# A change to a kernel

A Trainium2 kernel in raw Bass. Each change is traced through the code before it is run; then its result is given, and at the end why.

## The inputs

From the reference program:

~~~python
kernel_name = 'mk_conv_attn_hybrid_d4_conv_nchw256_r2_f30335'
~~~

The reference program's inputs, by name, type and shape:

~~~text
x: float32 [8, 128, 32, 32]
L0_conv_offset_w: float32 [18, 128, 3, 3]
L0_conv_offset_b: float32 [18]
L0_conv_weight: float32 [128, 128, 3, 3]
L0_conv_bias: float32 [128]
L1_conv_Wq: float32 [16, 128]
L1_conv_bq: float32 [16]
L1_conv_Wk: float32 [16, 128]
L1_conv_bk: float32 [16]
L1_conv_Wv: float32 [128, 128]
L1_conv_bv: float32 [128]
L1_conv_Wo: float32 [128, 128]
L1_conv_bo: float32 [128]
L2_attn_Wq: float32 [128, 128]
L2_attn_bq: float32 [128]
L2_attn_Wk: float32 [128, 128]
L2_attn_bk: float32 [128]
L2_attn_Wv: float32 [128, 128]
L2_attn_bv: float32 [128]
L2_ffn_gate_w: float32 [128, 8]
L2_ffn_gate_b: float32 [8]
L2_ffn_W1: float32 [8, 128, 256]
L2_ffn_b1: float32 [8, 256]
L2_ffn_W2: float32 [8, 256, 128]
L2_ffn_b2: float32 [8, 128]
L3_attn_W_qkv: float32 [384, 128]
L3_attn_b_qkv: float32 [384]
L3_attn_kln_w: float32 [16, 1, 8]
L3_attn_kln_b: float32 [16, 1, 8]
L3_attn_vln_w: float32 [16, 1, 8]
L3_attn_vln_b: float32 [16, 1, 8]
L3_attn_W_proj: float32 [128, 128]
L3_attn_b_proj: float32 [128]
L3_ffn_gate_w: float32 [128, 8]
L3_ffn_gate_b: float32 [8]
L3_ffn_W1: float32 [8, 128, 256]
L3_ffn_b1: float32 [8, 256]
L3_ffn_W2: float32 [8, 256, 128]
L3_ffn_b2: float32 [8, 128]
~~~

## The kernel

This version passes the check below. Parts that the changes do not touch are left out, as marked.

~~~python
from contextlib import ExitStack
import concourse.bass as bass
from concourse import mybir
F32 = mybir.dt.float32
BF16 = mybir.dt.bfloat16
ALU = mybir.AluOpType
ACT = mybir.ActivationFunctionType
AX = mybir.AxisListType
P = 128
B = 8
HW = 32
N = HW * HW
NT = N // P
C = 128
TAPS = 9
NOFF = 2 * TAPS
D1 = C // 8
E = 8
HID = 256
HC = HID // P
HEADC = 8
SLOTS = 2
ROWS = P // HW
GN_EPS, LN_EPS, HEAD_EPS = 1e-5, 1e-5, 1e-5
TOEP = N + (NT - 1) * P
REACH = 2
WIDE = 256
# ... lines 28 to 31 left out
def far_pieces(k):
    out = []
    for c, lo, hi in near_pieces(k):
        for a, b in ((0, lo), (hi, N)):
            while a < b:
                out.append((c, a, min(b, a + WIDE)))
                a += WIDE
    return out
NEAR = [(k, *p) for k in range(TAPS) for p in near_pieces(k)]
FAR = [(k, *p) for k in range(TAPS) for p in far_pieces(k)]
RING = 8
SPREAD_X, SPREAD_Y = 0, 2
BODIES = B // SLOTS
STEPS = 17
def paced(steps, **pauses):
    out = []
    for step in range(steps):
        out += [None] * pauses.get(f"s{step}", 0) + [step]
    return out
START_PLACES = dict(
    pe={1: 4, 3: 9, 7: 15, 8: 17, 15: 30},
    dve={0: 1, 2: 7, 4: 12, 6: 14, 8: 19, 9: 21, 10: 23, 11: 25, 13: 28, 16: 34},
    act={12: 30, 13: 31}, pool={5: 12})
MID0_PLACES = dict(
    pe={1: 3, 3: 8, 7: 15, 11: 16, 15: 22, 19: 23, 23: 28, 25: 29},
    dve={0: 0, 2: 6, 4: 11, 6: 13, 24: 32, 26: 33},
    act={10: 20, 14: 21, 18: 27, 22: 28}, pool={5: 11})
MID0_ATTENTION_PACE = paced(27, s1=1, s3=1, s7=3)
MID1_PACE = paced(27, s10=1, s11=5)
GATING_ATTENTION_PACE = paced(18, s2=2, s3=5, s10=1, s12=5, s14=1)
GATING_EXPERTS_PACE = paced(18, s0=2, s2=3, s3=5, s10=2, s12=6, s14=2)
BETWEEN_PACE = paced(48, s2=0, s3=3, s18=1, s20=3, s32=0, s33=3, s42=2)
NEXT_START_PACE = [None] * 6 + paced(17, s1=2, s3=2, s7=4, s15=6)
def placed(places):
    at = {n: step for step, n in places.items()}
    return [at.get(n) for n in range(max(at) + 1)]
def woven(work, pace):
    def side(i, n):
        if n < len(pace) and pace[n] is not None:
            work(i, pace[n])
    return side
def layout():
    early = dict(ident=(P, P), grp=(P, P), kvmask=(P, P), base=(NOFF, N), yneg=(P, NT), xneg=(P, 1),
                 offw=(C, 3 * 96), offb=(NOFF, 1), isy=(NOFF, 1), ones=(NOFF, P), w0=(C, TAPS * C), b0=(C, 1),
                 wq1=(C, D1), wk1=(C, D1), bq1=(D1, 1), bk1=(D1, 1), wv1=(C, C), bv1=(P, C), wo1=(C, C), bo1=(P, C),
                 wkv3=(C, 2 * C), bkv3=(P, 2 * C))
    late = dict(wq2=(C, C), wk2=(C, C), bq2=(C, 1), bk2=(C, 1), wv2=(C, C), bv2=(P, C), toep=(P, TOEP),
                low=(P, E * E),
                wq3=(C, C), bq3=(C, 1), lnw3=(P, 2 * C), lnb3=(P, 2 * C),
                wp3=(C, C), bp3=(P, C))
    for f in "ab":
        late.update({"gw" + f: (C, E), "gb" + f: (P, E), "w1" + f: (C, E * HID), "b1" + f: (P, E * HC),
                     "w2" + f: (P, E * HC * C), "b2" + f: (NT * E, NT * C)})
    return early, late
def columns(part):
    at, out = 0, {}
    for name, (p, n) in part.items():
        out[name] = (at, p, n)
        at += n
    return out, at
def build(nc, x, sel_in, early_in, late_in, out):
    early, late = layout()
    ecols, en = columns(early)
    lcols, ln = columns(late)
    with ExitStack() as ctx:
        def sb(name, shape, dt=F32):
            return ctx.enter_context(nc.sbuf_tensor(name, shape, dt))
        sems = {}
        def sem(name):
            if name not in sems:
                sems[name] = ctx.enter_context(nc.semaphore(name))
            return sems[name]
        early_sb, late_sb = sb("early_sb", [P, en]), sb("late_sb", [P, ln])
        def const(name):
            tile, cols = (early_sb, ecols) if name in ecols else (late_sb, lcols)
            at, p, n = cols[name]
            return tile[0:p, at:at + n]
        ident, grp = const("ident"), const("grp")
        sel = sb("sel_sb", [96, NOFF * P], BF16)
        xc = [sb(f"xc{s}", [P, N]) for s in range(SLOTS)]
        tok = [xc[s][:, :].rearrange("p (a b) -> p a b", a=NT) for s in range(SLOTS)]
        xrows = [sb(f"xrows{s}", [P, N + 2 * HW]) for s in range(SLOTS)]
        xn = [xrows[s][:, HW:HW + N] for s in range(SLOTS)]
        tn = [sb(f"tn{s}", [P, NT, C]) for s in range(SLOTS)]
        tnT = [sb(f"tnT{s}", [P, N]) for s in range(SLOTS)]
        qT = [sb(f"qT{s}", [P, N]) for s in range(SLOTS)]
        kT = [sb(f"kT{s}", [P, N]) for s in range(SLOTS)]
        ximg = [k[:, :] for k in kT]
        vt = [sb(f"vt{s}", [P, NT, C]) for s in range(SLOTS)]
        hx = [tn[s][:].rearrange("p a b -> p (a b)") for s in range(SLOTS)]
        offs = [sb(f"offs{s}", [96, N], BF16) for s in range(SLOTS)]
        big = sb("big", [P, NT * TAPS * C])
        z = big[:, :].rearrange("p (c k o) -> p c k o", c=NT, k=TAPS)
        kv = [big[:, 2 * N * s:2 * N * (s + 1)] for s in range(SLOTS)]
        hid = [big[:, (4 + r) * N:(5 + r) * N] for r in range(4)]
        prob = sb("prob", [P, 3 * N])
        pr = [prob[:, r * N:(r + 1) * N] for r in range(3)]
        pos, rest = prob[0:NOFF, 0:N], prob[0:NOFF, N:2 * N]
        dist = sb("dist", [P, 2 * RING * WIDE])
        ay = [dist[:, r * WIDE:(r + 1) * WIDE] for r in range(RING)]
        hat = [dist[:, (RING + r) * WIDE:(RING + r + 1) * WIDE] for r in range(RING)]
        offcut = [[tnT[s][0:NOFF, n * N // 2:(n + 1) * N // 2].bitcast(BF16) for n in range(2)] for s in range(SLOTS)]
        dymax = sb("dymax", [NOFF, 1])
        dyok = sb("dyok", [NOFF, P])
        isfar = [sb(f"isfar{s}", [1, 1], mybir.dt.int32) for s in range(SLOTS)]
        prT = [dist[:, r * N:(r + 1) * N].rearrange("p (a b) -> p a b", a=NT) for r in range(2)]
        mhalf = sb("mhalf", [P, NT])
# ... lines 139 to 149 left out
        gsum = [sb(f"gsum{s}", [P, NT]) for s in range(SLOTS)]
        cw = [sb(f"cw{s}", [P, NT, E]) for s in range(SLOTS)]
        cwT = [sb(f"cwT{s}", [NT * E, P]) for s in range(SLOTS)]
        bqs = sb("bqs", [P, 1])
        hm = [sb(f"hm{s}", [P, NT * 32]) for s in range(SLOTS)]
        kvm = [sb(f"kvm{s}", [P, P]) for s in range(SLOTS)]
        xo = [q[:, :] for q in qT]
        pair = [ctx.enter_context(nc.psum_tensor(f"pair{i}", [P, N], F32)) for i in range(4)]
        BANKS = ("0", "1", "2", "3a", "3b")
        p3 = {"3a": pair[3][:, 0:512], "3b": pair[3][:, 512:1024]}
        def released(ins, bank):
            return ins.then_inc(sem("free" + bank), 1)
        def mid0_bank(s, n):
            return ("3a", "3b")[n % 2] if s == 0 else "3b"
        def at(i, s, k, c):
            return i * (SLOTS * k) + (s * k + c)
        def at4(i, inst, k, c):
            return i * (4 * k) + (inst * k + c)
        UNITS = E * HC
        block = ctx.enter_context(nc.Block())
        @block.sync
        def _(sp):
            sp.dma_start(early_sb[:, :], early_in).then_inc(sem("early_loaded"), 16)
            sp.dma_start(sel[:, :], sel_in).then_inc(sem("early_loaded"), 16)
            with sp.Fori(0, BODIES) as i:
# ... lines 175 to 179 left out
        def _(pool):
# ... lines 181 to 185 left out
            def rsqrt(i, s, which, width):
                pool.wait_ge(sem(which + "_var"), at(i, s, 1, 1))
                pool.tensor_tensor(rstd[s][:, 0:width], var[s][:, 0:width], mhalf[:, 0:width],
                                   ALU.pow).then_inc(sem(which + "_rstd"), 1)
            def sampling(i, s, side):
                for n in range(1, len(NEAR), 2):
                    k, c, lo, hi = NEAR[n]
                    pool.wait_ge(sem("y_hats"), at(i, s, len(NEAR) // 2, n // 2 + 1))
                    pool.wait_ge(sem("hat_used"), at(i, s, len(NEAR), n + 1))
                    pool.tensor_tensor(hat[n % RING][:, 0:hi - lo], ay[n % RING][:, 0:hi - lo], hx[k % 2][:, lo:hi],
                                       ALU.mult).then_inc(sem("odd_hat_ready"), 1)
                    side(i, n // 2)
            def start(i, s, step):
                if step == 5:
                    rsqrt(i, s, "gn0", 1)
            def mid0(i, s, step):
                if step == 5:
                    rsqrt(i, s, "gn1", 1)
# ... lines 204 to 224 left out
        def _(pe):
# ... lines 226 to 228 left out
            def claim(bank):
                uses[bank] += 1
                pe.wait_ge(sem("free" + bank), now[0] * totals[bank] + uses[bank])
            def group(i, s, which, c):
                pe.wait_ge(sem(which + "_stat"), at(i, s, 2, c + 1))
                claim("3b")
                pe.matmul(p3["3b"][:, 0:1], grp, gst[s][:, c:c + 1], start=True, stop=True)\
                    .then_inc(sem(which + "_group"), 1)
            def half_product(i, bank, w, src, h, m, done):
                claim(bank)
                pe.matmul(p3[bank][0:m, :], w, src[:, h * 512:(h + 1) * 512], start=True, stop=True)\
                    .then_inc(sem(done), 1)
            def half_tiles(i, bank, src, w, h, done):
                claim(bank)
                for j in range(4):
                    t0 = (4 * h + j) * P
                    last = pe.matmul(p3[bank][:, j * P:(j + 1) * P], src[:, t0:t0 + P], w, start=True, stop=True)
                last.then_inc(sem(done), 1)
            def half_T(i, bank, src, h, done):
                claim(bank)
                for j in range(4):
                    last = pe.transpose(p3[bank][:, j * P:(j + 1) * P], src[:, 4 * h + j, :], ident)
                last.then_inc(sem(done), 1)
            def start(i, s, step):
                if step in (1, 3):
                    group(i, s, "gn0", step // 2)
                elif step in (7, 8):
# ... lines 256 to 260 left out
                    for ky in range(3):
                        last = pe.matmul(p3[bank][0:96, :], const("offw")[:, ky * 96:(ky + 1) * 96],
                                         xrows[s][:, HW * ky + 512 * h:HW * ky + 512 * h + 512],
                                         start=(ky == 0), stop=(ky == 2))
                    last.then_inc(sem("off_ready"), 1)
                elif step == 15:
                    pe.wait_ge(sem("dy_checked"), at(i, s, 1, 1))
                    claim("3a")
                    pe.matmul(p3["3a"][:, 0:1], dyok[:, :], const("ones")[:, 0:1], start=True, stop=True)\
                        .then_inc(sem("dy_count"), 1)
            def mid0(i, s, step):
                if step in (1, 3):
                    group(i, s, "gn1", step // 2)
                elif step in (7, 11, 15, 19):
                    n = (step - 7) // 4
                    if n == 0:
                        pe.wait_ge(sem("gn1_xn"), at(i, s, 1, 1))
                    half_product(i, mid0_bank(s, n), const(("wq1", "wk1")[n // 2]), xn[s], n % 2, D1, "proj1")
                elif step in (23, 25):
                    h = (step - 23) // 2
                    half_tiles(i, mid0_bank(s, h), xn[s], const("wv1"), h, "v1")
            def mid1(i, s, step):
                if step in (0, 2):
                    if step == 0:
                        pe.wait_ge(sem("o_kept"), at4(i, s, NT, NT))
                    half_T(i, "3b", tn[s], step // 2, "att1_T")
                elif step in (4, 6):
                    h = (step - 4) // 2
                    pe.wait_ge(sem("y1_kept"), at(i, s, 2, h + 1))
                    claim("3b")
                    for j in range(4):
                        t0 = (4 * h + j) * P
                        pe.matmul(p3["3b"][:, j * P:(j + 1) * P], xn[s][:, t0:t0 + P], const("wo1"), start=True, stop=False)
                        last = pe.matmul(p3["3b"][:, j * P:(j + 1) * P], xc[s][:, t0:t0 + P], ident, start=False, stop=True)
                    last.then_inc(sem("tok1"), 1)
                elif step in (11, 13):
                    if step == 11:
                        pe.wait_ge(sem("ln2_tn"), at(i, s, 1, 1))
                    half_T(i, "3b", tn[s], (step - 11) // 2, "ln2_T")
                elif step in (15, 17, 19, 21):
                    n = (step - 15) // 2
                    if n == 0:
                        pe.wait_ge(sem("ln2_tnT"), at(i, s, 2, 2))
                    half_product(i, "3b", const(("wq2", "wk2")[n // 2]), tnT[s], n % 2, C, "proj2")
                elif step in (23, 25):
                    half_tiles(i, "3b", tnT[s], const("wv2"), (step - 23) // 2, "v2")
            def gating(i, s, inst, which, f, step):
                if step in (3, 5):
                    if step == 3:
                        pe.wait_ge(sem(which + "_tn"), at(i, s, 1, 1))
                    half_T(i, "3b", tn[s], (step - 3) // 2, which + "_T")
                elif step == 7:
                    pe.wait_ge(sem(which + "_tnT"), at(i, s, 2, 2))
                    claim("3b")
                    for j in range(NT):
                        last = pe.matmul(p3["3b"][:, j * E:(j + 1) * E], tnT[s][:, j * P:(j + 1) * P], const("gw" + f),
                                         start=True, stop=True)
                    last.then_inc(sem("gate"), 1)
                elif step == 12:
                    pe.wait_ge(sem("cw"), at4(i, inst, 1, 1))
                    claim("3b")
                    pe.matmul(p3["3b"][0:NT * E, 0:P], cw[s][:, :, :].rearrange("p a b -> p (a b)"), ident,
                              start=True, stop=True).then_inc(sem("cw_T"), 1)
                elif step in (14, 16):
                    h = (step - 14) // 2
                    pe.wait_ge(sem("cwT_kept"), at4(i, inst, 1, 1))
                    claim("3b")
                    for j in range(4):
                        c0 = (4 * h + j) * C
                        last = pe.matmul(p3["3b"][:, j * P:(j + 1) * P], cwT[s][:, :], const("b2" + f)[:, c0:c0 + C],
                                         start=True, stop=True)
                    last.then_inc(sem("bias2"), 1)
            def layer3(i, s, step):
                if step in (3, 5):
# ... lines 335 to 341 left out
                elif step in (8, 10, 11, 12):
# ... lines 343 to 345 left out
                    for j in range(2):
                        t0 = (2 * g + j) * P
                        last = pe.matmul(p3[bank][:, j * 256:(j + 1) * 256], tnT[s][:, t0:t0 + P], const("wkv3"),
                                         start=True, stop=True)
                    last.then_inc(sem("kv3"), 1)
                elif step == 20:
                    kvs = kv[s].rearrange("p (a b) -> p a b", a=NT)
                    pe.wait_ge(sem("kv3_normed"), at(i, s, 1, 1))
                    claim("3a")
                    for j in range(NT):
                        last = pe.matmul(p3["3a"][:, 0:P], kvs[:, j, 0:C], kvs[:, j, C:2 * C],
                                         start=(j == 0), stop=(j == NT - 1))
                    last.then_inc(sem("state3"), 1)
                elif step in (22, 23):
                    if step == 22:
# ... lines 361 to 367 left out
            def between1(i, s, step):
                if step < 30:
                    layer3(i, s, step)
                else:
                    gating(i, s, 2 + s, "lnf3", "b", step - 30)
# ... lines 373 to 377 left out
            def chunks(i, s):
                for g in range(3 * NT):
                    c, third = divmod(g, 3)
                    bank = ("3a", "3b")[g % 2]
                    claim(bank)
                    pe.matmul(p3[bank][:, 0:384], xn[s][:, c * P:(c + 1) * P],
                              const("w0")[:, third * 384:(third + 1) * 384], start=True, stop=True)\
                        .then_inc(sem("z_ready"), 1)
            def sampling(i, s, side):
                pe.wait_ge(sem("offs_split"), at(i, s, 3, 3))
                def spread(k, bank):
# ... lines 389 to 395 left out
                def spread_row(bank, r):
# ... lines 397 to 399 left out
                    return last
                def sample(n, k, c, lo, hi, who, opened, final):
                    for a, b in ((lo, min(hi, 512)), (max(lo, 512), hi)):
                        if a < b:
# ... lines 404 to 406 left out
                            opened.add(bank)
                    last.then_inc(sem(who + "hat_used"), 1)
                spread(0, 1)
                spread(0, 2)
# ... lines 411 to 413 left out
                for n, (k, c, lo, hi) in enumerate(NEAR):
# ... lines 415 to 418 left out
                        pe.wait_ge(sem("odd_hat_ready"), at(i, s, len(NEAR) // 2, n // 2 + 1) + RING // 2)
                    if n == len(NEAR) - 1:
                        pe.wait_ge(sem("far_known"), at(i, s, 1, 1))
                    sample(n, k, c, lo, hi, "", opened, k == TAPS - 1)
                    if n % 2:
                        side(i, n // 2)
                flag = pe.value_load(isfar[s][0:1, 0:1], min_val=0, max_val=1)
                with pe.If(flag > 0):
                    first = {k: min(n for n, p in enumerate(FAR) if p[0] == k) for k in range(TAPS)}
                    for n, (k, c, lo, hi) in enumerate(FAR):
                        if n == 0:
                            for bank in (1, 2):
                                pe.wait_ge(sem(f"free{bank}"), now[0] * totals[str(bank)] + uses[str(bank)] + 1)
                            spread_far(0)
                        if k + 1 < TAPS and n == first[k + 1] - RING:
                            spread_far(k + 1)
                        pe.wait_ge(sem("far_hat_ready"), at(i, s, len(FAR), n + 1))
                        sample(n, k, c, lo, hi, "far_", opened, True)
                with pe.Else():
                    pe.drain().then_inc(sem("far_spread"), 2 * TAPS)
                    pe.drain().then_inc(sem("far_hat_used"), len(FAR))
            def attention(i, s, inst, rows, side):
                if inst < 2:
                    pe.wait_ge(sem("qk1_kept"), at(i, s, 4, 4))
                    pe.wait_ge(sem("v1_kept"), at(i, s, 2, 2))
                else:
                    pe.wait_ge(sem("qk2_kept"), at(i, s, 4, 4))
                    pe.wait_ge(sem("v2_kept"), at(i, s, 2, 2))
                for j in range(NT + 3):
                    if j < NT:
                        claim(str(j % 2))
                        for h in range(2):
                            last = pe.matmul(pair[j % 2][:, h * 512:(h + 1) * 512], qT[s][0:rows, j * P:(j + 1) * P],
                                             kT[s][0:rows, h * 512:(h + 1) * 512], start=True, stop=True)
                        last.then_inc(sem("energy"), 1)
                    side(i, 3 * j)
                    if 2 <= j < NT + 2:
                        jj = j - 2
                        if inst < 2:
                            pe.wait_ge(sem("prob_exp"), at4(i, inst, NT, jj + 1))
                        else:
                            pe.wait_ge(sem("prob_biased"), at(i, s, NT, jj + 1))
                        claim("2")
                        for m in range(NT):
                            last = pe.transpose(pair[2][:, m * P:(m + 1) * P], pr[jj % 3][:, m * P:(m + 1) * P], ident)
                        last.then_inc(sem("prob_T"), 1)
                    side(i, 3 * j + 1)
                    if j >= 3:
                        jj = j - 3
                        pe.wait_ge(sem("probT_kept"), at4(i, inst, NT, jj + 1))
                        claim("3a")
                        for m in range(NT):
                            last = pe.matmul(p3["3a"][:, 0:P], prT[jj % 2][:, m, :], vt[s][:, m, :],
                                             start=(m == 0), stop=(m == NT - 1))
                        last.then_inc(sem("pv"), 1)
                    side(i, 3 * j + 2)
            def experts(i, s, inst, which, f, side):
                pe.wait_ge(sem(which + "_tnT"), at(i, s, 2, 2))
                def hidden(u, h):
                    if h == 0:
                        claim(str(u % 2))
                    last = pe.matmul(pair[u % 2][:, h * 512:(h + 1) * 512], const("w1" + f)[:, u * P:(u + 1) * P],
                                     tnT[s][:, h * 512:(h + 1) * 512], start=True, stop=True)
                    if h:
                        last.then_inc(sem("hidden"), 1)
                for u in range(HC):
                    for h in range(2):
                        hidden(u, h)
                for e in range(E):
                    for n in range(4):
                        if e + 1 < E:
                            hidden(HC * (e + 1) + n // 2, n % 2)
                        side(i, 8 * e + n)
                    pe.wait_ge(sem("gelu"), at4(i, inst, UNITS, HC * (e + 1)))
                    claim("2")
                    for n in range(4):
                        for j in (2 * n, 2 * n + 1):
                            for h in range(HC):
                                w = (e * HC + h) * C
                                last = pe.matmul(pair[2][:, j * P:(j + 1) * P], hid[(HC * e + h) % 4][:, j * P:(j + 1) * P],
                                                 const("w2" + f)[:, w:w + C], start=(h == 0), stop=(h == HC - 1))
                        if n % 2:
                            last.then_inc(sem("expert"), 1)
                        side(i, 8 * e + 4 + n)
            def body(i, more):
                chunks(i, 0)
                sampling(i, 0, woven(lambda i, n: start(i, 1, n), placed(START_PLACES["pe"])))
                chunks(i, 1)
                sampling(i, 1, woven(lambda i, n: mid0(i, 0, n), placed(MID0_PLACES["pe"])))
                attention(i, 0, 0, D1, woven(lambda i, n: mid0(i, 1, n), MID0_ATTENTION_PACE))
                pe.wait_ge(sem("late_loaded"), 16)
                attention(i, 1, 1, D1, woven(lambda i, n: mid1(i, 0, n), MID1_PACE))
                attention(i, 0, 2, C, woven(lambda i, n: mid1(i, 1, n), MID1_PACE))
                attention(i, 1, 3, C, woven(lambda i, n: gating(i, 0, 0, "lnf2", "a", n), GATING_ATTENTION_PACE))
                experts(i, 0, 0, "lnf2", "a", woven(lambda i, n: gating(i, 1, 1, "lnf2", "a", n), GATING_EXPERTS_PACE))
                experts(i, 1, 1, "lnf2", "a", woven(lambda i, n: between1(i, 0, n), BETWEEN_PACE))
                experts(i, 0, 2, "lnf3", "b", woven(lambda i, n: between1(i, 1, n), BETWEEN_PACE))
                next_start = woven(lambda i, n: start(i + 1, 0, n), NEXT_START_PACE)
                def last_side(i, n):
                    if n < 4:
                        finish(i, 0, n)
                    elif more:
                        next_start(i, n)
                experts(i, 1, 3, "lnf3", "b", last_side)
                for step in range(2):
                    finish(i, 1, step)
# ... lines 525 to 528 left out
            with pe.Fori(0, BODIES - 1) as i:
                now[0] = i
                body(i, True)
            assert all(uses[b] - before[b] == totals[b] for b in BANKS), {b: uses[b] - before[b] for b in BANKS}
            uses.update(before)
# ... lines 534 to 536 left out
        def _(act):
            def half_out(i, s, bank, dst, h, ready, value, done, **kw):
                act.wait_ge(sem(ready), value)
                out = dst[:, h * 512:(h + 1) * 512]
                released(act.activation(out, p3[bank][0:dst.shape[0], :], ACT.Identity if kw else ACT.Copy, **kw), bank)
                act.drain().then_inc(sem(done), 1)
            def start(i, s, step):
                if step in (12, 13):
                    part = step - 11
                    act.wait_ge(sem("offs_cut"), at(i, s, 2, part))
                    act.activation(offs[s][32 * part:32 * part + NOFF, :], offcut[s][part - 1], ACT.Copy)\
                        .then_inc(sem("offs_split"), 1)
            def mid0(i, s, step):
                if step in (10, 14, 18, 22):
                    n = (step - 10) // 4
                    dst = (qT, kT)[n // 2][s][0:D1, :]
                    half_out(i, s, mid0_bank(s, n), dst, n % 2, "proj1", at(i, s, 4, n + 1), "qk1_kept",
                             bias=const(("bq1", "bk1")[n // 2]))
            def mid1(i, s, step):
                if step in (12, 14):
                    half_out(i, s, "3b", tnT[s], (step - 12) // 2, "ln2_T", at(i, s, 2, (step - 12) // 2 + 1), "ln2_tnT")
                elif step in (16, 18):
                    n = (step - 16) // 2
                    half_out(i, s, "3b", qT[s], n, "proj2", at(i, s, 4, n + 1), "qk2_kept", bias=bqs[:, 0:1],
                             scale=float(C) ** -0.5)
                elif step in (20, 22):
                    n = (step - 16) // 2
                    half_out(i, s, "3b", kT[s], n % 2, "proj2", at(i, s, 4, n + 1), "qk2_kept", bias=const("bk2"))
            def gating(i, s, inst, which, f, step):
                if step in (4, 6):
                    n = (step - 4) // 2
                    half_out(i, s, "3b", tnT[s], n, which + "_T", at(i, s, 2, n + 1), which + "_tnT")
                elif step == 9:
                    act.wait_ge(sem("logits"), at4(i, inst, 1, 1))
                    act.activation(lg[s][:, :, :], lg[s][:, :, :], ACT.Exp).then_inc(sem("gate_exp"), 1)
# ... lines 572 to 587 left out
            def between1(i, s, step):
                if step < 30:
                    layer3(i, s, step)
                else:
                    gating(i, s, 2 + s, "lnf3", "b", step - 30)
# ... lines 593 to 603 left out
            def chunks(i, s):
# ... lines 605 to 609 left out
                act.drain().then_inc(sem("z_kept"), 3 * NT // 2)
            def sampling(i, s, side):
                def x_distance(k):
                    return act.activation(hx[k % 2], pair[1][:, :], ACT.Abs, bias=const("xneg"))
                def x_hat(k):
                    act.drain()
                    act.activation(hx[k % 2], hx[k % 2], ACT.Relu, bias=1.0, scale=-1.0)
                def y_distance(n, c, lo, hi):
                    return act.activation(ay[n % RING][:, 0:hi - lo], pair[2][:, lo:hi], ACT.Abs, bias=const("yneg")[:, c:c + 1])
                for n, (k, c, lo, hi) in enumerate(NEAR):
                    if n % NT == 0:
                        act.wait_ge(sem("spread"), at(i, s, 2 * TAPS, 2 * k + 1))
                        released(x_distance(k), "1")
                        x_hat(k)
                        act.wait_ge(sem("spread"), at(i, s, 2 * TAPS, 2 * k + 2))
                    if n % 2 == 0:
                        act.wait_ge(sem("even_hat_ready"), at(i, s, len(NEAR) // 2, n // 2 + 1))
                        act.wait_ge(sem("odd_hat_ready"), at(i, s, len(NEAR) // 2, n // 2 + 1))
                    if n == len(NEAR) - 1:
                        act.wait_ge(sem("far_known"), at(i, s, 1, 1))
                    y_distance(n, c, lo, hi).then_inc(sem("ay_ready"), 1)
                    if n % NT == NT - 1:
                        act.drain().then_inc(sem("free2"), 1)
                    if n % 2:
                        side(i, n // 2)
                flag = act.value_load(isfar[s][0:1, 0:1], min_val=0, max_val=1)
                with act.If(flag > 0):
                    act.wait_ge(sem("even_hat_ready"), (at(i, s, len(NEAR) // 2, len(NEAR) // 2) + RING // 2))
                    act.wait_ge(sem("odd_hat_ready"), (at(i, s, len(NEAR) // 2, len(NEAR) // 2) + RING // 2))
                    for n, (k, c, lo, hi) in enumerate(FAR):
                        if n == 0 or FAR[n - 1][0] != k:
                            act.wait_ge(sem("far_spread"), at(i, s, 2 * TAPS, 2 * k + 1))
                            x_distance(k).then_inc(sem("far_free1"), 1)
                            x_hat(k)
                            act.wait_ge(sem("far_spread"), at(i, s, 2 * TAPS, 2 * k + 2))
                        if n >= RING:
                            act.wait_ge(sem("far_hat_ready"), at(i, s, len(FAR), n - RING + 1))
                        y_distance(n, c, lo, hi).then_inc(sem("far_ay_ready"), 1)
                        if n + 1 == len(FAR) or FAR[n + 1][0] != k:
                            act.drain().then_inc(sem("far_free2"), 1)
                with act.Else():
                    act.drain().then_inc(sem("far_free1"), TAPS)
                    act.drain().then_inc(sem("far_free2"), TAPS)
                    act.drain().then_inc(sem("far_ay_ready"), len(FAR))
            def attention(i, s, inst, side):
                for j in range(NT + 3):
                    if j < NT:
                        act.wait_ge(sem("nmax"), at4(i, inst, NT, j + 1))
                        act.activation(pr[j % 3], pair[j % 2][:, :], ACT.Exp, bias=nmax[s][:, j:j + 1],
                                       accum_out=rsum[s][:, j:j + 1]).then_inc(sem(f"free{j % 2}"), 1)
                        act.drain().then_inc(sem("prob_exp"), 1)
                    side(i, 3 * j)
                    if 2 <= j < NT + 2:
                        jj = j - 2
                        act.wait_ge(sem("prob_T"), at4(i, inst, NT, jj + 1))
                        act.wait_ge(sem("pv"), at4(i, inst, NT, jj + 1))
                        released(act.activation(prT[jj % 2].rearrange("p a b -> p (a b)"), pair[2][:, :], ACT.Copy), "2")
                        act.drain().then_inc(sem("probT_kept"), 1)
                    side(i, 3 * j + 1)
                    side(i, 3 * j + 2)
            def experts(i, s, inst, which, f, side):
                def gelu(u):
                    act.wait_ge(sem("hidden"), at4(i, inst, UNITS, u + 1))
                    act.activation(hid[u % 4], pair[u % 2][:, :], ACT.Gelu, bias=const("b1" + f)[:, u:u + 1])\
                        .then_inc(sem(f"free{u % 2}"), 1)
                    act.drain().then_inc(sem("gelu"), 1)
                for u in range(HC):
                    act.wait_ge(sem("expert"), at4(i, inst, 2 * E, 4))
                    gelu(u)
                for e in range(E):
                    for n in range(8):
                        side(i, 8 * e + n)
                        if n in (1, 3) and e + 1 < E:
                            act.wait_ge(sem("expert"), at4(i, inst, 2 * E, 2 * e + 4))
                            gelu(HC * (e + 1) + n // 2)
# ... lines 685 to 720 left out
        def _(dve):
# ... lines 722 to 753 left out
            def start(i, s, step):
# ... lines 755 to 782 left out
                elif step == 13:
                    dve.tensor_tensor(rest, pos, const("base"), ALU.subtract)
                    dve.drain()
                    dve.tensor_reduce(dymax[:, :], rest, AX.X, ALU.max, apply_absolute_value=True)
                    dve.drain()
                    dve.tensor_scalar(dymax[:, :], dymax[:, :], const("isy"), None, ALU.mult)
                    dve.drain()
                    dve.tensor_scalar(dyok[:, :], const("ones"), dymax[:, 0:1], float(REACH), ALU.mult, ALU.is_lt)\
                        .then_inc(sem("dy_checked"), 1)
                elif step == 16:
                    dve.wait_ge(sem("dy_count"), at(i, s, 1, 1))
                    released(dve.tensor_scalar(isfar[s][:, :], p3["3a"][0:1, 0:1], NOFF - 0.5, None, ALU.is_lt), "3a")
                    dve.drain().then_inc(sem("far_known"), 1)
            def keep_v(i, s, h, bank, ready, bias, done):
                dve.wait_ge(sem(ready), at(i, s, 2, h + 1))
                released(dve.tensor_tensor(vt[s][:, 4 * h:4 * h + 4, :], tiled(bank), over_tiles(const(bias), 4), ALU.add), bank)
                dve.drain().then_inc(sem(done), 1)
            def mid0(i, s, step):
                if step <= 6:
                    group_norm(i, s, "gn1", xc[s][:, :], step)
                elif step in (24, 26):
                    keep_v(i, s, (step - 24) // 2, mid0_bank(s, (step - 24) // 2), "v1", "bv1", "v1_kept")
            def layer_norm(i, s, which, step):
                if step == 0:
                    for j in range(NT):
                        dve.bn_stats(bst[s][:, 6 * j:6 * j + 6], tok[s][:, j, :])
                    dve.drain()
                    for j in range(NT):
                        dve.bn_aggr(mv[s][:, j, :], bst[s][:, 6 * j:6 * j + 6])
                    dve.drain()
                    dve.tensor_scalar(var[s][:, :], mv[s][:, :, 1], LN_EPS, None, ALU.add).then_inc(sem(which + "_var"), 1)
                elif step == 2:
                    dve.wait_ge(sem(which + "_rstd"), at(i, s, 1, 1))
# ... lines 816 to 820 left out
                    dve.drain().then_inc(sem(which + "_tn"), 1)
            def mid1(i, s, step):
                if step in (1, 3):
                    h = step // 2
                    cols = slice(512 * h, 512 * h + 512)
                    dve.wait_ge(sem("att1_T"), at(i, s, 2, h + 1))
                    released(dve.tensor_tensor(xn[s][:, cols], p3["3b"][:, :], xn[s][:, cols], ALU.add), "3b")
                    dve.drain().then_inc(sem("y1_kept"), 1)
                elif step in (5, 7):
                    h = (step - 5) // 2
                    dve.wait_ge(sem("tok1"), at(i, s, 2, h + 1))
                    released(dve.tensor_tensor(tn[s][:, 4 * h:4 * h + 4, :], tiled("3b"), over_tiles(const("bo1"), 4),
                                               ALU.add), "3b")
                elif step == 8:
                    dve.drain()
                    dve.tensor_copy(tok[s][:, :, :], tn[s][:, :, :])
                    dve.drain()
                    layer_norm(i, s, "ln2", 0)
                elif step == 10:
                    layer_norm(i, s, "ln2", 2)
                elif step in (24, 26):
                    keep_v(i, s, (step - 24) // 2, "3b", "v2", "bv2", "v2_kept")
            def gating(i, s, inst, which, f, step):
                if step in (0, 2):
                    layer_norm(i, s, which, step)
# ... lines 846 to 944 left out
            def between1(i, s, step):
                if step < 30:
                    layer3(i, s, step)
                else:
                    gating(i, s, 2 + s, "lnf3", "b", step - 30)
            def chunks(i, s):
# ... lines 951 to 955 left out
                dve.drain().then_inc(sem("z_kept"), 3 * NT // 2)
            def sampling(i, s, side):
                def y_hat(n, lo, hi):
                    dve.tensor_scalar(ay[n % RING][:, 0:hi - lo], ay[n % RING][:, 0:hi - lo], 1.0, 0.0, ALU.subtract, ALU.min)
                def product(n, k, lo, hi):
                    return dve.tensor_tensor(hat[n % RING][:, 0:hi - lo], ay[n % RING][:, 0:hi - lo], hx[k % 2][:, lo:hi],
                                             ALU.mult)
                def hats(n):
                    dve.wait_ge(sem("ay_ready"), at(i, s, len(NEAR), n + 2))
                    for m in (n, n + 1):
                        y_hat(m, *NEAR[m][2:])
                hats(0)
                dve.drain().then_inc(sem("y_hats"), 1)
                for n in range(0, len(NEAR), 2):
                    if n + 2 < len(NEAR):
                        hats(n + 2)
                        dve.drain().then_inc(sem("y_hats"), 1)
                    dve.wait_ge(sem("hat_used"), at(i, s, len(NEAR), n + 2))
                    if n == len(NEAR) - 2:
                        dve.wait_ge(sem("far_known"), at(i, s, 1, 1))
                    k, c, lo, hi = NEAR[n]
                    product(n, k, lo, hi).then_inc(sem("even_hat_ready"), 1)
                    side(i, n // 2)
                flag = dve.value_load(isfar[s][0:1, 0:1], min_val=0, max_val=1)
                with dve.If(flag > 0):
                    dve.wait_ge(sem("hat_used"), at(i, s, len(NEAR), len(NEAR)) + RING)
                    for n, (k, c, lo, hi) in enumerate(FAR):
                        dve.wait_ge(sem("far_ay_ready"), at(i, s, len(FAR), n + 1))
                        y_hat(n, lo, hi)
                        dve.drain()
                        if n >= RING:
                            dve.wait_ge(sem("far_hat_used"), at(i, s, len(FAR), n - RING + 1))
                        product(n, k, lo, hi).then_inc(sem("far_hat_ready"), 1)
                with dve.Else():
                    dve.drain().then_inc(sem("far_hat_ready"), len(FAR))
                dve.wait_ge(sem("hat_used"), at(i, s, len(NEAR), len(NEAR)) + RING)
                dve.wait_ge(sem("far_hat_used"), at(i, s, len(FAR), len(FAR)))
                released(dve.scalar_tensor_tensor(xc[s][:, :], pair[0][:, :], const("b0"), ximg[s][:, :], ALU.add, ALU.add), "0")
                dve.drain()
            def attention(i, s, inst, side):
                for j in range(NT + 3):
                    if j < NT:
                        dve.wait_ge(sem("energy"), at4(i, inst, NT, j + 1))
                        dve.tensor_reduce(nmax[s][:, j:j + 1], pair[j % 2][:, :], AX.X, ALU.max, negate=True)\
                            .then_inc(sem("nmax"), 1)
                    side(i, 3 * j)
                    if inst >= 2 and 1 <= j <= NT:
                        jj = j - 1
                        off = (NT - 1 - jj) * P
                        dve.wait_ge(sem("prob_exp"), at4(i, inst, NT, jj + 1))
                        dve.tensor_tensor_reduce(out=pr[jj % 3], in0=pr[jj % 3], in1=const("toep")[:, off:off + N],
                                                 scale=1.0, scalar=0.0, op0=ALU.mult, op1=ALU.add,
                                                 accum_out=rsum[s][:, jj:jj + 1])
                        dve.drain().then_inc(sem("prob_biased"), 1)
                    side(i, 3 * j + 1)
                    if j >= 3:
                        jj = j - 3
                        dve.wait_ge(sem("pv"), at4(i, inst, NT, jj + 1) + 2)
                        dve.reciprocal(rinv[s][:, jj:jj + 1], rsum[s][:, jj:jj + 1])
                        dve.drain()
                        if inst < 2:
                            ins = dve.tensor_scalar(tn[s][:, jj, :], p3["3a"][:, 0:P], rinv[s][:, jj:jj + 1], None, ALU.mult)
                        else:
                            ins = dve.scalar_tensor_tensor(tok[s][:, jj, :], p3["3a"][:, 0:P], rinv[s][:, jj:jj + 1],
                                                           tok[s][:, jj, :], ALU.mult, ALU.add)
                        released(ins, "3a")
                        dve.drain().then_inc(sem("o_kept"), 1)
                    side(i, 3 * j + 2)
            def experts(i, s, inst, side):
                for e in range(E):
                    for n in range(8):
                        side(i, 8 * e + n)
                        if n in (5, 7):
                            h = n // 2 - 2
                            dve.wait_ge(sem("expert"), at4(i, inst, 2 * E, 2 * e + h + 1) + 4)
                            for j in range(4 * h, 4 * h + 4):
                                ins = dve.scalar_tensor_tensor(tok[s][:, j, :], pair[2][:, j * P:(j + 1) * P],
                                                               cw[s][:, j, e:e + 1], tok[s][:, j, :], ALU.mult, ALU.add)
                            if h:
                                released(ins, "2")
                            dve.drain()
# ... lines 1037 to 1061 left out
            for name in ("wkv3", "bkv3"):
# ... lines 1063 to 1068 left out
                dve.drain()
                dve.tensor_tensor(weights, weights, inner(means, HEADC), ALU.subtract)
            dve.drain()
            with dve.Fori(0, BODIES - 1) as i:
                body(i, True)
            body(BODIES - 1, False)
def packed(part, arrays, np):
    cols, n = columns(part)
    out = np.zeros((P, n), np.float32)
    for name, (at, p, width) in cols.items():
        out[0:p, at:at + width] = arrays[name]
    return out
def kernel(**inputs):
    import ml_dtypes
    import numpy as np
    import concourse.bacc as bacc
    from concourse.bass_utils import run_bass_kernel_spmd
    w = {k: np.asarray(v) for k, v in inputs.items()}
    f = np.float32
    def rows(v):
        return np.broadcast_to(v.reshape(1, -1), (P, v.size))
    p, n = np.arange(P), np.arange(N)
    tap = np.arange(TAPS)
    base = np.stack([n // HW + (tap // 3)[:, None] - 1, n % HW + (tap % 3)[:, None] - 1], 1).reshape(NOFF, N)
    gap = np.abs(np.arange(TOEP)[None, :] - (NT - 1) * P - p[:, None]).astype(np.float64)
    decay = (gap + 1e-9) ** (0.1 - 1.5)
    toep = decay / 1e-9 ** (0.1 - 1.5) + 1e-9
    toep = np.where(gap == 0, 1.0 + 1e-9, toep)
    head = p // HEADC
    a = dict(ident=np.eye(P), grp=(p[:, None] // 4 == p // 4) / 4.0, kvmask=(head[:, None] == head) / float(N),
             base=base, yneg=-(ROWS * np.arange(NT)[None, :] + p[:, None] // HW), xneg=-(p[:, None] % HW), toep=toep,
             low=rows((np.arange(E)[None, :] < np.arange(E)[:, None]).astype(f)))
    offw = np.zeros((C, 3, 3, 32), f)
    offw[..., 0:NOFF] = w["L0_conv_offset_w"].transpose(1, 2, 3, 0)
    a.update(offw=offw.reshape(C, -1), isy=(np.arange(NOFF)[:, None] + 1) % 2, ones=np.ones((NOFF, P)), offb=w["L0_conv_offset_b"][:, None],
             w0=w["L0_conv_weight"].transpose(1, 2, 3, 0).reshape(C, -1), b0=w["L0_conv_bias"][:, None],
             wq1=w["L1_conv_Wq"].T, wk1=w["L1_conv_Wk"].T, bq1=w["L1_conv_bq"][:, None], bk1=w["L1_conv_bk"][:, None],
             wv1=w["L1_conv_Wv"].T, bv1=rows(w["L1_conv_bv"]), wo1=w["L1_conv_Wo"].T, bo1=rows(w["L1_conv_bo"]))
    a.update(wq2=w["L2_attn_Wq"].T, wk2=w["L2_attn_Wk"].T, bq2=w["L2_attn_bq"][:, None], bk2=w["L2_attn_bk"][:, None],
             wv2=w["L2_attn_Wv"].T, bv2=rows(w["L2_attn_bv"]))
    wqkv = w["L3_attn_W_qkv"].reshape(C // HEADC, 3, HEADC, C).transpose(1, 3, 0, 2).reshape(3, C, C)
    bqkv = w["L3_attn_b_qkv"].reshape(C // HEADC, 3, HEADC).transpose(1, 0, 2).reshape(3, C)
    a.update(wq3=wqkv[0], bq3=bqkv[0][:, None], wkv3=np.concatenate([wqkv[1], wqkv[2]], 1), bkv3=rows(bqkv[1:]),
             lnw3=rows(np.concatenate([w["L3_attn_kln_w"].reshape(-1), w["L3_attn_vln_w"].reshape(-1)])),
             lnb3=rows(np.concatenate([w["L3_attn_kln_b"].reshape(-1), w["L3_attn_vln_b"].reshape(-1)])),
             wp3=w["L3_attn_W_proj"].T, bp3=rows(w["L3_attn_b_proj"]))
    for name, layer in (("a", "L2_ffn_"), ("b", "L3_ffn_")):
        b2 = np.zeros((NT * E, NT * C), f)
        for j in range(NT):
            b2[j * E:(j + 1) * E, j * C:(j + 1) * C] = w[layer + "b2"]
        a["gw" + name] = w[layer + "gate_w"]
        a["gb" + name] = rows(w[layer + "gate_b"])
        a["w1" + name] = w[layer + "W1"].transpose(1, 0, 2).reshape(C, -1)
        a["b1" + name] = w[layer + "b1"].reshape(E * HC, P).T
        a["w2" + name] = w[layer + "W2"].reshape(E * HC, P, C).transpose(1, 0, 2).reshape(P, -1)
        a["b2" + name] = b2
    early, late = layout()
# ... lines 1126 to 1131 left out
    args = [nc.dram_tensor(k, v.shape, mybir.dt.from_np(v.dtype), kind="ExternalInput").ap() for k, v in arrays.items()]
    result = nc.dram_tensor("result", (B, C, HW, HW), F32, kind="ExternalOutput").ap()
# ... lines 1134 to 1137 left out
~~~

## The check

Each version is built for the chip and then run in the instruction-level simulator with its race detector on. The run must end, and the outputs must be finite and agree with the reference within bounds. A version can fail by a data race, a semaphore race, a deadlock, NaN or inf, wrong values, a read of memory that it has not written, or a refusal by the build. The simulator fills memory that was never written with NaN and refuses most reads of bytes that still belong to an earlier tile.

## Change 1, to the kernel above

~~~diff
--- before.py
+++ after.py
@@ -2,6 +2,7 @@
 import concourse.bass as bass
 from concourse import mybir
 F32 = mybir.dt.float32
+F32R = mybir.dt.float32r
 BF16 = mybir.dt.bfloat16
 ALU = mybir.AluOpType
 ACT = mybir.ActivationFunctionType
@@ -54,7 +55,7 @@
     act={12: 30, 13: 31}, pool={5: 12})
 MID0_PLACES = dict(
     pe={1: 3, 3: 8, 7: 15, 11: 16, 15: 22, 19: 23, 23: 28, 25: 29},
-    dve={0: 0, 2: 6, 4: 11, 6: 13, 24: 32, 26: 33},
+    dve={0: 0, 2: 6, 4: 11, 6: 13, 12: 21, 16: 22, 20: 27, 24: 32, 26: 33},
     act={10: 20, 14: 21, 18: 27, 22: 28}, pool={5: 11})
 MID0_ATTENTION_PACE = paced(27, s1=1, s3=1, s7=3)
 MID1_PACE = paced(27, s10=1, s11=5)
@@ -73,7 +74,7 @@
 def layout():
     early = dict(ident=(P, P), grp=(P, P), kvmask=(P, P), base=(NOFF, N), yneg=(P, NT), xneg=(P, 1),
                  offw=(C, 3 * 96), offb=(NOFF, 1), isy=(NOFF, 1), ones=(NOFF, P), w0=(C, TAPS * C), b0=(C, 1),
-                 wq1=(C, D1), wk1=(C, D1), bq1=(D1, 1), bk1=(D1, 1), wv1=(C, C), bv1=(P, C), wo1=(C, C), bo1=(P, C),
+                 wq1=(C, P), wk1=(C, P), bq1=(P, 1), bk1=(P, 1), wv1=(C, C), bv1=(P, C), wo1=(C, C), bo1=(P, C),
                  wkv3=(C, 2 * C), bkv3=(P, 2 * C))
     late = dict(wq2=(C, C), wk2=(C, C), bq2=(C, 1), bk2=(C, 1), wv2=(C, C), bv2=(P, C), toep=(P, TOEP),
                 low=(P, E * E),
@@ -116,6 +117,9 @@
         tnT = [sb(f"tnT{s}", [P, N]) for s in range(SLOTS)]
         qT = [sb(f"qT{s}", [P, N]) for s in range(SLOTS)]
         kT = [sb(f"kT{s}", [P, N]) for s in range(SLOTS)]
+        qkT_end = nc.sbuf_base
+        q1, k1 = ([nc.alloc_sbuf_tensor_at(f"{name}{s}", [P, N], F32R, offset=qkT_end - 4 * N * (2 * SLOTS - SLOTS * n - s))
+                   for s in range(SLOTS)] for n, name in enumerate(("q1_", "k1_")))
         ximg = [k[:, :] for k in kT]
         vt = [sb(f"vt{s}", [P, NT, C]) for s in range(SLOTS)]
         hx = [tn[s][:].rearrange("p a b -> p (a b)") for s in range(SLOTS)]
@@ -159,6 +163,9 @@
         p3 = {"3a": pair[3][:, 0:512], "3b": pair[3][:, 512:1024]}
         def released(ins, bank):
             return ins.then_inc(sem("free" + bank), 1)
+        def qk1_full(s, n):
+            place = (hx, tnT)[n // 2][s]
+            return place[:, 512 * (n % 2):512 * (n % 2) + 512]
         def mid0_bank(s, n):
             return ("3a", "3b")[n % 2] if s == 0 else "3b"
         def at(i, s, k, c):
@@ -275,7 +282,7 @@
                     n = (step - 7) // 4
                     if n == 0:
                         pe.wait_ge(sem("gn1_xn"), at(i, s, 1, 1))
-                    half_product(i, mid0_bank(s, n), const(("wq1", "wk1")[n // 2]), xn[s], n % 2, D1, "proj1")
+                    half_product(i, mid0_bank(s, n), const(("wq1", "wk1")[n // 2]), xn[s], n % 2, P, "proj1")
                 elif step in (23, 25):
                     h = (step - 23) // 2
                     half_tiles(i, mid0_bank(s, h), xn[s], const("wv1"), h, "v1")
@@ -437,7 +444,7 @@
                 with pe.Else():
                     pe.drain().then_inc(sem("far_spread"), 2 * TAPS)
                     pe.drain().then_inc(sem("far_hat_used"), len(FAR))
-            def attention(i, s, inst, rows, side):
+            def attention(i, s, inst, queries, keys, side):
                 if inst < 2:
                     pe.wait_ge(sem("qk1_kept"), at(i, s, 4, 4))
                     pe.wait_ge(sem("v1_kept"), at(i, s, 2, 2))
@@ -448,8 +455,8 @@
                     if j < NT:
                         claim(str(j % 2))
                         for h in range(2):
-                            last = pe.matmul(pair[j % 2][:, h * 512:(h + 1) * 512], qT[s][0:rows, j * P:(j + 1) * P],
-                                             kT[s][0:rows, h * 512:(h + 1) * 512], start=True, stop=True)
+                            last = pe.matmul(pair[j % 2][:, h * 512:(h + 1) * 512], queries[s][:, j * P:(j + 1) * P],
+                                             keys[s][:, h * 512:(h + 1) * 512], start=True, stop=True)
                         last.then_inc(sem("energy"), 1)
                     side(i, 3 * j)
                     if 2 <= j < NT + 2:
@@ -505,11 +512,11 @@
                 sampling(i, 0, woven(lambda i, n: start(i, 1, n), placed(START_PLACES["pe"])))
                 chunks(i, 1)
                 sampling(i, 1, woven(lambda i, n: mid0(i, 0, n), placed(MID0_PLACES["pe"])))
-                attention(i, 0, 0, D1, woven(lambda i, n: mid0(i, 1, n), MID0_ATTENTION_PACE))
+                attention(i, 0, 0, q1, k1, woven(lambda i, n: mid0(i, 1, n), MID0_ATTENTION_PACE))
                 pe.wait_ge(sem("late_loaded"), 16)
-                attention(i, 1, 1, D1, woven(lambda i, n: mid1(i, 0, n), MID1_PACE))
-                attention(i, 0, 2, C, woven(lambda i, n: mid1(i, 1, n), MID1_PACE))
-                attention(i, 1, 3, C, woven(lambda i, n: gating(i, 0, 0, "lnf2", "a", n), GATING_ATTENTION_PACE))
+                attention(i, 1, 1, q1, k1, woven(lambda i, n: mid1(i, 0, n), MID1_PACE))
+                attention(i, 0, 2, qT, kT, woven(lambda i, n: mid1(i, 1, n), MID1_PACE))
+                attention(i, 1, 3, qT, kT, woven(lambda i, n: gating(i, 0, 0, "lnf2", "a", n), GATING_ATTENTION_PACE))
                 experts(i, 0, 0, "lnf2", "a", woven(lambda i, n: gating(i, 1, 1, "lnf2", "a", n), GATING_EXPERTS_PACE))
                 experts(i, 1, 1, "lnf2", "a", woven(lambda i, n: between1(i, 0, n), BETWEEN_PACE))
                 experts(i, 0, 2, "lnf3", "b", woven(lambda i, n: between1(i, 1, n), BETWEEN_PACE))
@@ -549,9 +556,13 @@
             def mid0(i, s, step):
                 if step in (10, 14, 18, 22):
                     n = (step - 10) // 4
-                    dst = (qT, kT)[n // 2][s][0:D1, :]
-                    half_out(i, s, mid0_bank(s, n), dst, n % 2, "proj1", at(i, s, 4, n + 1), "qk1_kept",
-                             bias=const(("bq1", "bk1")[n // 2]))
+                    bank = mid0_bank(s, n)
+                    bias = const(("bq1", "bk1")[n // 2])
+                    cols = slice(512 * (n % 2), 512 * (n % 2) + 512)
+                    act.wait_ge(sem("proj1"), at(i, s, 4, n + 1))
+                    act.activation(qk1_full(s, n), p3[bank][:, :], ACT.Identity, bias=bias)
+                    released(act.activation((q1, k1)[n // 2][s][:, cols], p3[bank][:, :], ACT.Identity, bias=bias), bank)
+                    act.drain().then_inc(sem("qk1_high"), 1)
             def mid1(i, s, step):
                 if step in (12, 14):
                     half_out(i, s, "3b", tnT[s], (step - 12) // 2, "ln2_T", at(i, s, 2, (step - 12) // 2 + 1), "ln2_tnT")
@@ -800,7 +811,15 @@
             def mid0(i, s, step):
                 if step <= 6:
                     group_norm(i, s, "gn1", xc[s][:, :], step)
-                elif step in (24, 26):
+                if step in (12, 16, 20, 24):
+                    n = (step - 12) // 4
+                    cols = slice(512 * (n % 2), 512 * (n % 2) + 512)
+                    dve.wait_ge(sem("qk1_high"), at(i, s, 4, n + 1))
+                    for lo, hi in (((64, 128),), ((32, 64), (96, 128)))[n // 2]:
+                        part = (q1, k1)[n // 2][s][lo:hi, cols]
+                        dve.tensor_tensor(part, qk1_full(s, n)[lo:hi, :], part.bitcast(F32), ALU.subtract)
+                    dve.drain().then_inc(sem("qk1_kept"), 1)
+                if step in (24, 26):
                     keep_v(i, s, (step - 24) // 2, mid0_bank(s, (step - 24) // 2), "v1", "bv1", "v1_kept")
             def layer_norm(i, s, which, step):
                 if step == 0:
@@ -1087,6 +1106,10 @@
     f = np.float32
     def rows(v):
         return np.broadcast_to(v.reshape(1, -1), (P, v.size))
+    def groups(v):
+        out = np.zeros((v.shape[0], P // 32, 32), f)
+        out[:, :, 0:v.shape[1]] = v[:, None, :]
+        return out.reshape(-1, P)
     p, n = np.arange(P), np.arange(N)
     tap = np.arange(TAPS)
     base = np.stack([n // HW + (tap // 3)[:, None] - 1, n % HW + (tap % 3)[:, None] - 1], 1).reshape(NOFF, N)
@@ -1102,7 +1125,8 @@
     offw[..., 0:NOFF] = w["L0_conv_offset_w"].transpose(1, 2, 3, 0)
     a.update(offw=offw.reshape(C, -1), isy=(np.arange(NOFF)[:, None] + 1) % 2, ones=np.ones((NOFF, P)), offb=w["L0_conv_offset_b"][:, None],
              w0=w["L0_conv_weight"].transpose(1, 2, 3, 0).reshape(C, -1), b0=w["L0_conv_bias"][:, None],
-             wq1=w["L1_conv_Wq"].T, wk1=w["L1_conv_Wk"].T, bq1=w["L1_conv_bq"][:, None], bk1=w["L1_conv_bk"][:, None],
+             wq1=groups(w["L1_conv_Wq"].T), wk1=groups(w["L1_conv_Wk"].T),
+             bq1=groups(w["L1_conv_bq"][None, :]).T, bk1=groups(w["L1_conv_bk"][None, :]).T,
              wv1=w["L1_conv_Wv"].T, bv1=rows(w["L1_conv_bv"]), wo1=w["L1_conv_Wo"].T, bo1=rows(w["L1_conv_bo"]))
     a.update(wq2=w["L2_attn_Wq"].T, wk2=w["L2_attn_Wk"].T, bq2=w["L2_attn_bq"][:, None], bk2=w["L2_attn_bk"][:, None],
              wv2=w["L2_attn_Wv"].T, bv2=rows(w["L2_attn_bv"]))
~~~

### Trace

1. The diff, in order.
 - New constant `F32R`.
 - `MID0_PLACES["dve"]` gains steps 12, 16, 20 at places 21, 22, 27.
 - `wq1`, `wk1`, `bq1`, `bk1` widen from D1=16 to P=128.
 - `q1`, `k1` are F32R tensors placed over `qT`, `kT`.
 - `qk1_full(s, n)` names halves of `hx[s]` (n=0,1) and `tnT[s]` (n=2,3).
 - PE `mid0` multiplies 128 output rows.
 - `attention` takes `queries, keys` in place of `rows`; the four call sites change.
 - ACT `mid0` does two activations per half and increments the new `qk1_high`.
 - DVE `mid0` subtracts on partition slices and increments `qk1_kept`.
 - The host gains `groups` and replicated weights and biases.

2. Placement of `q1`, `k1`. `qkT_end = nc.sbuf_base` is taken just after `qT0, qT1, kT0, kT1`, each 4096 bytes per partition. The offsets back from the end are 4·4096, 3·4096 for q1 and 2·4096, 1·4096 for k1. These match `qT0, qT1, kT0, kT1` if the allocations are contiguous, which 4096-byte sizes suggest. Space grows by 2·112 columns, or 896 bytes; the total cannot be formed, since lines are left out.

3. Arithmetic. `groups` puts 16 values and 16 zeros in each of four 32-row groups, so all 128 rows of the projection are written. For q the residual goes into partitions 64:128; for k into 32:64 and 96:128. The groups then give qh·kh, qh·kl, ql·kh, ql·kl, whose sum is the full product. The zero rows add nothing. DVE slices start at 64, 32 and 96, and both inputs of each start in the same quadrant. Matmul operands are both F32R. The numbers close.

4. PSUM bank of the projection. ACT reads `p3[bank]` twice and only the second activation is `released`. ACT is strict FIFO by the Trainium skill's PSUM page, and the release belongs to the later instruction. `act.drain().then_inc(sem("qk1_high"), 1)` then covers both SBUF writes for DVE. Closed.

5. Counts and deadlock. `qk1_high` gets 4 per slot; DVE waits for `at(i, s, 4, n + 1)`, so 1 to 4 for i=0, s=0 and 5 to 8 for s=1. `qk1_kept` again gets 4, now from DVE. In sampling, DVE place 21 follows product 42, and hats(44) before it needed `ay_ready` for piece 45, so ACT has already passed place 20 (after piece 41). Place 22 needs ACT place 21 likewise. Places 27 and 27, 28 and 32 are in order as well. In the attention pace ACT steps 10, 14, 18, 22 precede DVE steps 12, 16, 20, 24. No cycle appears.

6. Is the scratch `hx[0]` free when slot 0's `mid0` uses it? `sampling(i, 1, woven(... mid0(i, 0, n), placed(MID0_PLACES...)))` weaves it into slot 1's sampling. There `hx[k % 2]` holds the x hats of tap k, and `hx = tn[s]` for both slots: even taps use `hx[0]`, whichever slot samples. So `qk1_full(0, 0)` and `qk1_full(0, 1)` share bytes with live x hats.

7. Times by hand. `n % NT == 0` begins a tap, so eight pieces per tap: tap 4 is pieces 32 to 39, tap 5 is 40 to 47, tap 6 is 48 to 55. `act={10: 20, 14: 21, ...}` and `side(i, n // 2)` on odd n put step 10 after piece 41 and step 14 after piece 43, both in tap 5. Tap 5 itself uses `hx[1]`. The question becomes whether all products of tap 4, which read `hx[0]`, are known complete.

8. What ACT has waited for. At even n it waits `even_hat_ready` and `odd_hat_ready` for n//2+1 (base aside). The consumers wait for `... n // 2 + 1) + RING // 2`, so the semaphores carry a head start of 4. At n=40 the wait is 21, so 17 real even products: pieces 0 to 32, and odd pieces to 33. Products 34 to 39 of tap 4 are not covered.

9. Another wait could cover them. Step 10 waits `proj1` ≥ its first half; PE issues that at step 7, place 15, after sampling piece 31. Its `gn1_xn` wait depends on DVE step 6 at place 13, about product 26. The PE bank claim is of bank 3a, earlier still. None of these comes after product 34. The `spread` wait for tap 5 is met at piece 40; the lines that issue it are left out, but PE can spread ahead. The original code's own protection of `hx` fits this: x_distance(6) at n=48 follows the n=46 wait of 24, which is 20 real products, pieces to 38 and 39. So tap 4 is known finished only at n=46.

10. The collision. After piece 41 ACT writes `hx[0][:, 0:512]` by `act.activation(qk1_full(s, n), ...)`. DVE `product(34)` and Pool piece 35 read `hx[k % 2][:, lo:hi]` for chunks 2 and 3, whose image rows 8 to 15 plus the near reach lie around the first half. `near_pieces` is left out, but a near window around its own chunk must include such columns. No semaphore orders the write after these reads. Step 14 after piece 43 repeats it: the n=42 wait covers pieces to 34 and 35, while 36 to 39 read columns in the second half.

11. The reverse end of the window: DVE reads `qk1_full(0, 1)` after product 44, while ACT's x_distance(6) rewrites all of `hx[0]` at n=48, having waited for products only up to 38 and 39. No printed wait of ACT on `qk1_kept` exists, so this read and write are also unordered on the printed lines, subject to the left-out spread code.

12. Remaining scratch. `tnT[0]` holds `offcut[0]`, consumed before slot 0's sampling, so n=2,3 are clear. For slot 1, `mid0` runs during attention 0, which writes `tn[0]` only; `hx[1]`'s last reads precede the end of sampling, and hat waits cover them. `k1[0]` overwrites `ximg[0]` after slot 0's residual was read. Clear.

13. Weighing. Numerics, counts and banks hold. The certain fault is step 10: the full-precision query scratch overwrites tap 4's x hats with no order against DVE and Pool readers, followed by the step 11 pair. Wrong values might follow on some timings, but with the race detector on the unordered access should be met first. Forecast: a data race on `hx[0]`.

Verdict before the run: it fails with a data race (chance of passing: 8 in 100).

### Result

The version failed with a data race.

~~~text
RaceCondition: Single-core race (core 0)
WRITE(tn0) without proper synchronization with prior op READ(tn0) which is Pool instruction #65, but this WRITE is only synchronized with Pool instructions through #64.
Prior Instruction I-488 :  PL TensorTensor wait:S[hat_used]>=R[Pool_tmp_485] out=[dt.float32@dist_set+2816:[[4096, 128], [1, 256]]] in=[dt.float32@dist_set+768:[[4096, 128], [1, 256]], dt.float32@tn0_set+320:[[1024, 128], [1, 256]]] op=AluOpType.mult  update:S[odd_hat_ready]++1
Current Instruction I-12831 : ACT Activation wait:S[proj1]>=R[Activation_tmp_12828] out=[dt.float32@tn0_set:[[1024, 128], [1, 512]]] in=[dt.float32@pair3_set:[[1024, 128], [1, 512]], dt.float32@early_sb_set+3244:[[4270, 128], [1, 1]], 1, 0] func=ActivationFunctionType.Identity 
~~~

## Trying a fix

Steps 6 to 10 found this. I-12831 is ACT's `qk1_full(0, 0)` write of `tn0` columns 0 to 511; I-488, Pool's unsynchronised #65, reads columns 320 to 575. Slot 0's q scratch needs storage outside the hats; `vt[s]` stays idle until `keep_v`, curing step 11 too.

~~~diff
--- before.py
+++ after.py
@@ -165,5 +165,5 @@
             return ins.then_inc(sem("free" + bank), 1)
         def qk1_full(s, n):
-            place = (hx, tnT)[n // 2][s]
+            place = (vt[s][:].rearrange("p a b -> p (a b)"), tnT[s])[n // 2]
             return place[:, 512 * (n % 2):512 * (n % 2) + 512]
         def mid0_bank(s, n):
~~~

The q scratch no longer touches `hx`. DVE reads it at steps 12 and 16, before its own `keep_v` writes at 24 and 26; earlier PE reads of `vt` precede the product counted by `proj1`. Slot 1's scratch uses `vt[1]` while attention 0 reads `vt[0]`. Counts and space are unchanged. The remaining risks are a left-out use of `vt`, and the F32R views or their accuracy, which the race may have hidden. A pass is likelier than not. Chance of passing: 80 in 100.

The patched version passed the check.

The pass confirms that slot 0's query scratch no longer races with the hats; the patched version was not run on a chip. The patch cures the fault, adds no wait and gives up neither overlap nor any part of the change. "`vt[s]` stays idle until `keep_v`" rests partly on left-out lines; the run met no conflict there. Step 11's pair goes with the same line, though no run reported it.

## Why change 1 failed

The deciding rule, from the code and message, is that a write must be ordered after every earlier read of its bytes; for a reader on another engine that takes a wait or a chain of waits. Before the change, `mid0` on ACT wrote only `qT` and `kT`, so on the printed lines only ACT's `x_distance` and `x_hat` rewrote the hats' buffers during sampling, behind its hat waits.

A chip is at risk too: the Trainium skill's overview calls unsynced concurrent access a real hazard, and a late Pool could multiply by query values. Not run.

The trace in hindsight. The forecast of a data race was right. Steps 8 to 10 decided it, and they hold.

The message settles the doubt about the left-out `near_pieces` for this chunk: the columns read overlap the columns written. The DVE half of the claim, `product(34)`, is not reported.

Step 11's second pair, the DVE scratch read against x_distance(6), was not reported and leans on left-out `spread` lines; the patched version lacks it, since the scratch is no longer in `hx`. Step 2 assumed contiguous allocation. The message did not test that or step 12's clearances; the patched version passed with the placement and the `tnT` scratch unchanged, but moved slot 1's query scratch to `vt[1]`.

To carry over. When a change borrows a buffer as scratch inside woven work, list what the host loop keeps there under another index (`hx[k % 2]`, not the slot). Then subtract the semaphore's head start from the writer's last wait to see which readers it really covers.
